# Raw-Bass fused block for eight sequences: causal attention with split-bf16 logits, two layernorms and a channel-mix FFN, software-pipelined over five engines with hand-placed semaphores

A Trainium2 kernel in raw Bass, reviewed for correctness before it was run.

## The reference

~~~python
import numpy as np
import jax
import jax.numpy as jnp
def _softmax(x, axis=-1):
    return jax.nn.softmax(x, axis=axis)
def _gelu(x):
    return jax.nn.gelu(x, approximate=True)
def _silu(x):
    return jax.nn.silu(x)
def _sigmoid(x):
    return jax.nn.sigmoid(x)
def _layernorm(x, axis=-1, eps=1e-05):
    m = jnp.mean(x, axis=axis, keepdims=True)
    v = jnp.var(x, axis=axis, keepdims=True)
    return (x - m) / jnp.sqrt(v + eps)
def _scatter_add(tgt, idx, src, axis=0):
    return tgt.at[idx].add(src)
def _segment_sum(src, seg, n):
    return jax.ops.segment_sum(src, seg, n)
kernel_name = 'mk_seq_postln_d1_jaxref_r8_047b36'
def setup_inputs(seed: int=0):
    np.random.seed(seed)
    _w = jnp.asarray
    def _L0_attn_setup():
        import jax, jax.numpy as jnp
        import numpy as np
        B, T, C = (4, 256, 128)
        NH = 16
        HS = C // NH
        key = jax.random.key(seed)
        k1, k2, k3, k4, k5 = jax.random.split(key, 5)
        s_in = 1.0 / np.sqrt(C)
        x = jax.random.normal(k1, (B, T, C), dtype=jnp.float32)
        w_attn = jax.random.normal(k2, (C, 3 * C), dtype=jnp.float32) * s_in
        b_attn = jnp.zeros((3 * C,), dtype=jnp.float32)
        w_proj = jax.random.normal(k3, (C, C), dtype=jnp.float32) * s_in
        b_proj = jnp.zeros((C,), dtype=jnp.float32)
        return {'x': x, 'w_attn': w_attn, 'b_attn': b_attn, 'w_proj': w_proj, 'b_proj': b_proj}
    _L0_attn_in = _L0_attn_setup()
    def _L0_ffn_setup():
        import jax, jax.numpy as jnp
        import numpy as np
        DIM = 128
        def _reference_tuple_inner(x, W_r, W_k, W_v, mu_r, mu_k):
            B, T, C = x.shape
            x_prev = jnp.concatenate([jnp.zeros((B, 1, C), x.dtype), x[:, :-1, :]], axis=1)
            xr = mu_r * x + (1.0 - mu_r) * x_prev
            xk = mu_k * x + (1.0 - mu_k) * x_prev
            r = jax.nn.sigmoid(jnp.einsum('btc,dc->btd', xr, W_r))
            k = jnp.einsum('btc,dc->btd', xk, W_k)
            k_act = jnp.square(jax.nn.relu(k))
            out = r * jnp.einsum('btc,dc->btd', k_act, W_v)
            new_state = x[:, -1, :]
            return (out, new_state)
        key = jax.random.key(seed)
        ks = jax.random.split(key, 6)
        B, T, C = (8, 256, DIM)
        x = jax.random.normal(ks[0], (B, T, C), dtype=jnp.float32)
        s = 1.0 / np.sqrt(C)
        W_r = jax.random.uniform(ks[1], (C, C), jnp.float32, -s, s)
        W_k = jax.random.uniform(ks[2], (C, C), jnp.float32, -s, s)
        W_v = jax.random.uniform(ks[3], (C, C), jnp.float32, -s, s)
        mu_r = jax.random.uniform(ks[4], (C,), jnp.float32)
        mu_k = jax.random.uniform(ks[5], (C,), jnp.float32)
        return {'x': x, 'W_r': W_r, 'W_k': W_k, 'W_v': W_v, 'mu_r': mu_r, 'mu_k': mu_k}
    _L0_ffn_in = _L0_ffn_setup()
    _d = {'L0_attn_x': _L0_attn_in['x'], 'L0_attn_w_attn': _L0_attn_in['w_attn'], 'L0_attn_b_attn': _L0_attn_in['b_attn'], 'L0_attn_w_proj': _L0_attn_in['w_proj'], 'L0_attn_b_proj': _L0_attn_in['b_proj'], 'L0_ffn_W_r': _L0_ffn_in['W_r'], 'L0_ffn_W_k': _L0_ffn_in['W_k'], 'L0_ffn_W_v': _L0_ffn_in['W_v'], 'L0_ffn_mu_r': _L0_ffn_in['mu_r'], 'L0_ffn_mu_k': _L0_ffn_in['mu_k']}
    _x0 = _d['L0_attn_x']
    _d['L0_attn_x'] = jax.random.normal(jax.random.fold_in(jax.random.key(seed), 1), (8, 512, 128), dtype=_x0.dtype)
    del _x0
    return _d
def reference(L0_attn_x, L0_attn_w_attn, L0_attn_b_attn, L0_attn_w_proj, L0_attn_b_proj, L0_ffn_W_r, L0_ffn_W_k, L0_ffn_W_v, L0_ffn_mu_r, L0_ffn_mu_k):
    def _L0_attn_ref(x, w_attn, b_attn, w_proj, b_proj):
        import jax, jax.numpy as jnp
        import numpy as np
        B, T, C = (4, 256, 128)
        NH = 16
        HS = C // NH
        Bsz, Tlen, Cdim = x.shape
        qkv = x @ w_attn + b_attn
        q, k, v = jnp.split(qkv, 3, axis=2)
        def heads(t):
            return t.reshape(Bsz, Tlen, NH, HS).transpose(0, 2, 1, 3)
        q, k, v = (heads(q), heads(k), heads(v))
        scale = 1.0 / np.sqrt(HS).astype(np.float32)
        att = jnp.einsum('bhqd,bhkd->bhqk', q, k) * scale
        causal = jnp.tril(jnp.ones((Tlen, Tlen), dtype=bool))
        att = jnp.where(causal, att, -jnp.inf)
        att = jax.nn.softmax(att, axis=-1)
        y = jnp.einsum('bhqk,bhkd->bhqd', att, v)
        y = y.transpose(0, 2, 1, 3).reshape(Bsz, Tlen, Cdim)
        return y @ w_proj + b_proj
    def _L0_ffn_ref(x, W_r, W_k, W_v, mu_r, mu_k):
        import jax, jax.numpy as jnp
        import numpy as np
        DIM = 128
        def _reference_tuple_inner(x, W_r, W_k, W_v, mu_r, mu_k):
            B, T, C = x.shape
            x_prev = jnp.concatenate([jnp.zeros((B, 1, C), x.dtype), x[:, :-1, :]], axis=1)
            xr = mu_r * x + (1.0 - mu_r) * x_prev
            xk = mu_k * x + (1.0 - mu_k) * x_prev
            r = jax.nn.sigmoid(jnp.einsum('btc,dc->btd', xr, W_r))
            k = jnp.einsum('btc,dc->btd', xk, W_k)
            k_act = jnp.square(jax.nn.relu(k))
            out = r * jnp.einsum('btc,dc->btd', k_act, W_v)
            new_state = x[:, -1, :]
            return (out, new_state)
        return _reference_tuple_inner(x, W_r, W_k, W_v, mu_r, mu_k)[0]
    x = L0_attn_x
    x = _layernorm(x + _L0_attn_ref(x, L0_attn_w_attn, L0_attn_b_attn, L0_attn_w_proj, L0_attn_b_proj), axis=-1)
    x = _layernorm(x + _L0_ffn_ref(x, L0_ffn_W_r, L0_ffn_W_k, L0_ffn_W_v, L0_ffn_mu_r, L0_ffn_mu_k), axis=-1)
    return x
_drawn_inputs = setup_inputs
def setup_inputs(seed=0):
    import zlib
    import numpy as np
    out = dict(_drawn_inputs(seed))
    spreads = {'L0_attn_b_attn': (0.0, 0.1), 'L0_attn_b_proj': (0.0, 0.1)}
    factors = {'L0_ffn_W_r': 3.02, 'L0_ffn_mu_r': 6.064}
    for name, (base, spread) in spreads.items():
        noise = np.random.default_rng([zlib.crc32(name.encode()), seed]).standard_normal(out[name].shape)
        drawn = base * np.exp(spread * noise) if base else spread * noise
        out[name] = jnp.asarray(drawn.astype(out[name].dtype))
    for name, factor in factors.items():
        out[name] = (out[name] * factor).astype(out[name].dtype)
    return out
~~~

## The kernel

A first version; none has passed the check yet.

The kernel runs the whole attention, layernorm, FFN, layernorm block for eight sequences as one software pipeline, with a runtime loop over sequences 2 to 5. Queries and keys are split into three bf16 parts and stacked along the contraction axis, so that one bf16 matmul gives near-fp32 logits. Two extra rows, holding the row maximum against -1, subtract the maximum inside the same matmul. Two shared PSUM banks carry all transposes and projections under counted full/read semaphores, while the other six serve maxima, exponentials and weighted values.

~~~python
from contextlib import ExitStack
import concourse.bass as bass
from concourse import mybir
F32 = mybir.dt.float32
BF16 = mybir.dt.bfloat16
U32 = mybir.dt.uint32
ALU = mybir.AluOpType
ACT = mybir.ActivationFunctionType
AX_X = mybir.AxisListType.X
P = 128
NB, T, C = 8, 512, 128
NH = 16
HD = C // NH
NT = T // P
HG = 4
SLOTS = NH // HG
SCALE = float(HD) ** -0.5
EPS = 1e-5
MASKED = -1e30
Q_PARTS = (0, 0, 0, 1, 1, 2)
K_PARTS = (0, 1, 2, 0, 1, 0)
MAX_ROW = len(Q_PARTS) * HD
VW = 32
PCOL = (0, 512, 1024, 896)
PW = 1280
EX_UNITS = 10
MX_UNITS = 12
MX_BANKS = 3
EX_BANKS = 2
SHARED_ORDER = (
    "maxT0 Y0 xT q k v "
    "maxT1 Y1 ynT proj "
    "maxT2 Y2 x1T "
    "maxT3 Y3 kT r kv"
).split()
HEAD_ORDER = "xT q k v wT bp maxT3".split()
TAIL_ORDER = "Y0 Y1 ynT proj x1T kT r kv".split()
SHARED_BANK = dict.fromkeys("maxT0 maxT1 maxT2 maxT3 xT k ynT x1T kT wT".split(), 0) | \
    dict.fromkeys("Y0 Y1 Y2 Y3 q v proj r kv bp".split(), 1)
def shared_uses():
    n, at = [0, 0], {}
    for name in HEAD_ORDER:
        n[SHARED_BANK[name]] += 1
        at[-1, name] = n[SHARED_BANK[name]]
    for b in range(NB):
        for name in SHARED_ORDER:
            prev_missing = b == 0 and name in ("Y0", "Y1", "ynT", "proj", "x1T", "kT", "r", "kv")
            next_missing = b == NB - 1 and name in ("xT", "q", "k", "v", "maxT3")
            if not (prev_missing or next_missing):
                n[SHARED_BANK[name]] += 1
                at[b, name] = n[SHARED_BANK[name]]
    for name in TAIL_ORDER:
        n[SHARED_BANK[name]] += 1
        at[NB, name] = n[SHARED_BANK[name]]
    return at
SHARED_USES = shared_uses()
LOOP_FROM, LOOP_TO = 2, 6
def shared_use(name, b):
    if isinstance(b, int):
        return SHARED_USES[b, name]
    first = SHARED_USES[LOOP_FROM, name]
    per = SHARED_USES[LOOP_FROM + 1, name] - first
    return (b - LOOP_FROM) * per + first
def wait(eng, sem, value):
    if not isinstance(value, int) or value > 0:
        eng.wait_ge(sem, value)
def wait_apart(eng, sem, value):
    wait(eng, sem, value)
    if not isinstance(value, int):
        eng.wait_ge(sem, 1)
def block_kernel(nc, x, w_attn, b_attn, w_proj, b_proj, W_r, W_k, W_v, mu_r, mu_k, out):
    with ExitStack() as ctx:
        def sb(name, shape, dt=F32):
            return ctx.enter_context(nc.sbuf_tensor(name, shape, dt))
        def sem(name):
            return ctx.enter_context(nc.semaphore(name))
        ident = sb("ident", [P, P])
        ident_b = sb("ident_b", [P, P], BF16)
        mask_b = sb("mask_b", [P, P], BF16)
        neg_one = sb("neg_one", [2 * NH, T], BF16)
        zero_b = sb("zero_b", [2 * NH, T], BF16)
        w_in = sb("w_in", [P, 3 * C])
        w_q = sb("w_q", [P, C])
        w_k = sb("w_k", [P, C])
        w_o = sb("w_o", [P, C])
        w_ffn = sb("w_ffn", [P, 3, C])
        w_ffnT = sb("w_ffnT", [P, 3, C])
        b_q = sb("b_q", [P, 1])
        b_k = sb("b_k", [P, 1])
        b_v = sb("b_v", [P, 1])
        b_v_wide = sb("b_v_wide", [P, P])
        b_o = sb("b_o", [P, C])
        b_out = sb("b_out", [P, C])
        mu = [sb(f"mu{i}", [P, 1]) for i in range(2)]
        mu_rest = [sb(f"mu_rest{i}", [P, 1]) for i in range(2)]
        exponent = sb("exponent", [P, NT])
        x_in = [sb(f"x_in{i}", [P, NT, C]) for i in range(2)]
        x_res = [sb(f"x_res{i}", [P, NT, C]) for i in range(2)]
        xT = sb("xT", [P, T])
        q_part = sb("q_part", [P, 3, T], BF16)
        k_part = sb("k_part", [P, 3, T], BF16)
        q_rest = sb("q_rest", [P, T])
        k_rest = sb("k_rest", [P, T])
        q_st = [sb(f"q_st{i}", [P, NH, T], BF16) for i in range(2)]
        k_st = [sb(f"k_st{i}", [P, NH, T], BF16) for i in range(2)]
        vals = [sb(f"vals{i}", [P, NT, NH, VW]) for i in range(2)]
        yn = sb("yn", [P, NT, C])
        ynT = sb("ynT", [P, T])
        h1 = sb("h1", [P, NT, C])
        x1 = sb("x1", [P, NT, C])
        mix_cur = [sb(f"mix_cur{i}", [P, T]) for i in range(2)]
        mix_prev = [sb(f"mix_prev{i}", [P, T]) for i in range(2)]
        mixT = [sb(f"mixT{i}", [P, T]) for i in range(2)]
        gate = sb("gate", [P, NT, C])
        relu = sb("relu", [P, T])
        kact = sb("kact", [P, T])
        gated = sb("gated", [P, NT, C])
        h2 = sb("h2", [P, NT, C])
        o_sb = sb("o_sb", [P, NT, C])
        stats = [sb(f"stats{i}", [P, NT, 6]) for i in range(2)]
        mv = [sb(f"mv{i}", [P, NT, 2]) for i in range(2)]
        var_eps = [sb(f"var_eps{i}", [P, NT]) for i in range(2)]
        rstd = [sb(f"rstd{i}", [P, NT]) for i in range(2)]
        m_max = [sb(f"m_max{i}", [P, NT, HG]) for i in range(2)]
        m_part = sb("m_part", [P, NT, 2, HG], BF16)
        m_rows = sb("m_rows", [2 * HG, T], BF16)
        probs = [sb(f"probs{i}", [P, HG, PW]) for i in range(2)]
        yT = sb("yT", [P, T])
        rden = sb("rden", [P, NT, HG])
        def bank_of(name):
            return ctx.enter_context(nc.psum_tensor(name, [P, T], F32))
        mx_ps = [bank_of(f"mx_ps{i}") for i in range(MX_BANKS)]
        ex_ps = [bank_of(f"ex_ps{i}") for i in range(EX_BANKS)]
        pv_ps = bank_of("pv_ps")
        sh_ps = [bank_of(f"sh_ps{i}") for i in range(2)]
        w_in_loaded, w_loaded = sem("w_in_loaded"), sem("w_loaded")
        b_qk_loaded, vecs_loaded = sem("b_qk_loaded"), sem("vecs_loaded")
        xin_loaded = [sem(f"xin_loaded{i}") for i in range(2)]
        xres_loaded = [sem(f"xres_loaded{i}") for i in range(2)]
        consts_g = sem("consts_g")
        consts_v = sem("consts_v")
        ones_stacked = sem("ones_stacked")
        q_stacked, k_stacked = sem("q_stacked"), sem("k_stacked")
        rows_stacked = sem("rows_stacked")
        mx_full, mx_read = sem("mx_full"), sem("mx_read")
        ex_full, exp_done = sem("ex_full"), sem("exp_done")
        m_hi, m_parts = sem("m_hi"), sem("m_parts")
        causal = sem("causal")
        pv_done, yT_done, rden_done = sem("pv_done"), sem("yT_done"), sem("rden_done")
        sh_full = [sem(f"sh_full{i}") for i in range(2)]
        sh_read = [sem(f"sh_read{i}") for i in range(2)]
        high = [sem("q_high"), sem("k_high")]
        mid = [sem("q_mid"), sem("k_mid")]
        low = [sem("q_low"), sem("k_low")]
        xres_ready = sem("xres_ready")
        bn = [sem("bn1"), sem("bn2")]
        mean_var = [sem("mean_var1"), sem("mean_var2")]
        var_ready = [sem("var_ready1"), sem("var_ready2")]
        rstd_ready = [sem("rstd_ready1"), sem("rstd_ready2")]
        x1_done, o_done, h2_done = sem("x1_done"), sem("o_done"), sem("h2_done")
        mixed = sem("mixed")
        kact_done = sem("kact_done")
        stored = sem("stored")
        x_d = x.rearrange("b (t p) c -> b p t c", p=P)
        out_d = out.rearrange("b (t p) c -> b p t c", p=P)
        Q_DMAS = 16 * (len(Q_PARTS) + 1)
        K_DMAS = 16 * len(K_PARTS)
        def fixed(b):
            return isinstance(b, int)
        def has_prev(b):
            return not fixed(b) or b >= 1
        def has_next(b):
            return not fixed(b) or b <= NB - 2
        def exists(b, g):
            return not fixed(b) or 0 <= SLOTS * b + g < NB * SLOTS
        def over_sequences(eng, body):
            for b in range(LOOP_FROM):
                body(b, b % 2)
            with eng.Fori(LOOP_FROM // 2, LOOP_TO // 2) as i:
                for par in range(2):
                    body(i * 2 + par, par)
            for b in range(LOOP_TO, NB):
                body(b, b % 2)
        def wait_full(eng, name, b):
            i = SHARED_BANK[name]
            wait(eng, sh_full[i], shared_use(name, b))
            return sh_ps[i], sh_read[i]
        def wait_read(eng, name, b):
            wait(eng, sh_read[SHARED_BANK[name]], shared_use(name, b))
        block = ctx.enter_context(nc.Block())
        @block.sync
        def _(sp):
            def stack(which, b, par):
                wait_apart(sp, exp_done, (b - 1) * (SLOTS * EX_UNITS))
                wait(sp, low[which], b + 1)
                st, part_of, sem_of = ((q_st[par], q_part, q_stacked), (k_st[par], k_part, k_stacked))[which]
                if which == 0:
                    sp.dma_start(st[MAX_ROW:MAX_ROW + 2, :, :], zero_b[:, :]).then_inc(q_stacked, 16)
                for band, part in enumerate((Q_PARTS, K_PARTS)[which]):
                    sp.dma_start(st[band * HD:(band + 1) * HD, :, :], part_of[:, part, :]).then_inc(sem_of, 16)
            def stack_maxima(b, par, g, step_b, name):
                wait_read(sp, name, step_b)
                sp.dma_start(q_st[par][MAX_ROW:MAX_ROW + 2, g * HG:(g + 1) * HG, :],
                             m_rows[:, :]).then_inc(rows_stacked, 16)
            def store(b):
                wait(sp, o_done, b * NT + NT)
                sp.dma_start(out_d[b], o_sb[:, :, :]).then_inc(stored, 16)
            sp.dma_start(x_in[0][:, :, :], x_d[0]).then_inc(xin_loaded[0], 16)
            sp.dma_start(w_in[:, :], w_attn).then_inc(w_in_loaded, 16)
            sp.dma_start(b_q[:, :], b_attn[0:C].rearrange("(h d a) -> d h a", d=HD, a=1),
                         allow_slow_non_contiguous=True).then_inc(b_qk_loaded, 16)
            sp.dma_start(b_k[:, :], b_attn[C:2 * C].rearrange("(h d a) -> d h a", d=HD, a=1),
                         allow_slow_non_contiguous=True).then_inc(b_qk_loaded, 16)
            for w, wd in enumerate((W_r, W_k, W_v)):
                sp.dma_start(w_ffn[:, w, :], wd).then_inc(w_loaded, 16)
            sp.dma_start(w_o[:, :], w_proj).then_inc(w_loaded, 16)
            sp.dma_start(b_v[:, :], b_attn[2 * C:3 * C].rearrange("(p a) -> p a", a=1)).then_inc(vecs_loaded, 16)
            sp.dma_start(b_o[:, :], b_proj.partition_broadcast(P)).then_inc(vecs_loaded, 16)
            for i, m in enumerate((mu_r, mu_k)):
                sp.dma_start(mu[i][:, :], m.rearrange("(p a) -> p a", a=1)).then_inc(vecs_loaded, 16)
            sp.wait_ge(consts_g, 5)
            sp.dma_start(k_st[0][MAX_ROW:MAX_ROW + 2, :, :], neg_one[:, :]).then_inc(ones_stacked, 16)
            sp.wait_ge(consts_v, 1)
            stack(0, 0, 0)
            stack(1, 0, 0)
            sp.dma_start(x_in[1][:, :, :], x_d[1]).then_inc(xin_loaded[1], 16)
            sp.wait_ge(consts_g, 12)
            sp.dma_start(k_st[1][MAX_ROW:MAX_ROW + 2, :, :], neg_one[:, :]).then_inc(ones_stacked, 16)
            sp.wait_ge(consts_v, 7)
            stack_maxima(0, 0, 0, -1, "maxT3")
            def body(b, par):
                for g in range(SLOTS):
                    if g == 0:
                        if not fixed(b) or b >= 2:
                            wait_read(sp, "proj", b - 1)
                        sp.dma_start(x_res[par][:, :, :], x_d[b]).then_inc(xres_loaded[par], 16)
                    if exists(b, g + 1):
                        if g < SLOTS - 1:
                            stack_maxima(b, par, g + 1, b, f"maxT{g}")
                        else:
                            stack_maxima(b + 1, 1 - par, 0, b, f"maxT{g}")
                    if g < 2 and has_next(b):
                        stack(g, b + 1, 1 - par)
                    if g == 2 and (not fixed(b) or b >= 2):
                        store(b - 2)
                    if g == 3 and (not fixed(b) or b + 2 < NB):
                        wait_read(sp, "xT", b - 1)
                        sp.dma_start(x_in[par][:, :, :], x_d[b + 2]).then_inc(xin_loaded[par], 16)
            over_sequences(sp, body)
            store(NB - 2)
            store(NB - 1)
            sp.wait_ge(stored, 16 * NB)
        @block.tensor
        def _(pe):
            mm = pe.matmul
            def bank(name, b):
                i = SHARED_BANK[name]
                wait(pe, sh_read[i], shared_use(name, b) - 1)
                return sh_ps[i], sh_full[i]
            def transpose4(name, b, src):
                ps, full = bank(name, b)
                for t in range(NT):
                    last = pe.transpose(ps[:, t * P:(t + 1) * P], src(t), ident[:, :])
                last.then_inc(full, 1)
            def product4(name, b, lhs, rhs):
                ps, full = bank(name, b)
                for t in range(NT):
                    last = mm(ps[:, t * P:(t + 1) * P], lhs[:, t * P:(t + 1) * P], rhs, start=True, stop=True)
                last.then_inc(full, 1)
            def product(name, b, lhs, rhs):
                ps, full = bank(name, b)
                mm(ps[:, :], lhs, rhs, start=True, stop=True).then_inc(full, 1)
            def x_transposed(step_b, b, par):
                wait(pe, xin_loaded[par], (b // 2 + 1) * 16 if fixed(b) else (b - par) * 8 + 16)
                transpose4("xT", step_b, lambda t: x_in[par][:, t, :])
            def queries_keys(step_b):
                wait_read(pe, "xT", step_b)
                product("q", step_b, w_q[:, :], xT[:, :])
                product("k", step_b, w_k[:, :], xT[:, :])
            def values(step_b):
                product4("v", step_b, xT, w_in[:, 2 * C:3 * C])
            def maxima(b, par, g, hh):
                if g == 0 and hh == 0:
                    wait(pe, q_stacked, b * Q_DMAS + Q_DMAS)
                    wait(pe, k_stacked, b * K_DMAS + K_DMAS)
                u0 = 6 * (hh // 2) + 2 * (hh % 2)
                units = [[(hh, 3)], [(hh, 2)]]
                if hh % 2:
                    units += [[(hh - 1, 1), (hh, 1)], [(hh - 1, 0), (hh, 0)]]
                for u, parts in enumerate(units, u0):
                    wait(pe, mx_read, b * (SLOTS * MX_UNITS) + (g * MX_UNITS + u - MX_BANKS + 1))
                    ps, at = mx_ps[u % MX_BANKS], 0
                    for h, t in parts:
                        n, hd = (t + 1) * P, g * HG + h
                        mm(ps[:, at:at + n], q_st[par][:, hd, t * P:(t + 1) * P], k_st[par][:, hd, 0:n],
                           start=True, stop=False, skip_group_check=True)
                        at += n
                        last = mm(ps[:, at - P:at], ident_b[:, :], mask_b[:, :],
                                  start=False, stop=True, skip_group_check=True)
                    last.then_inc(mx_full, 1)
            def logits(b, par, g, hh):
                if hh == 0:
                    wait(pe, rows_stacked, b * (SLOTS * 16) + (g * 16 + 16))
                units = [[(hh, 0)], [(hh, 1), (hh, 3)]]
                if hh % 2:
                    units.append([(hh - 1, 2), (hh, 2)])
                for u, parts in enumerate(units, 5 * (hh // 2) + 2 * (hh % 2)):
                    wait(pe, exp_done, b * (SLOTS * EX_UNITS) + (g * EX_UNITS + u - EX_BANKS + 1))
                    ps, at = ex_ps[u % EX_BANKS], 0
                    for h, t in parts:
                        n, hd = T - t * P, g * HG + h
                        last = mm(ps[:, at:at + n], k_st[par][:, hd, t * P:(t + 1) * P], q_st[par][:, hd, t * P:T],
                                  start=True, stop=True)
                        at += n
                    last.then_inc(ex_full, 1)
            def max_transposed(name, step_b, b, g):
                wait(pe, m_parts, b * SLOTS + (g + 1))
                ps, full = bank(name, step_b)
                for t in range(NT):
                    last = mm(ps[0:2 * HG, t * P:(t + 1) * P], m_part[:, t, :, :], ident_b[:, :],
                              start=True, stop=True)
                last.then_inc(full, 1)
            def weighted_values(b, par, g, t):
                if t == 0:
                    wait(pe, causal, b * (SLOTS * 2 * NT) + (g + 1) * (2 * NT))
                    wait(pe, yT_done, b * SLOTS + g)
                if g == 0 and t == 0:
                    wait_read(pe, "v", b - 1)
                for h in range(HG):
                    last = mm(pv_ps[h * VW:(h + 1) * VW, t * P:T], vals[par][:, t, g * HG + h, :],
                              probs[g % 2][:, h, PCOL[t]:PCOL[t] + T - t * P],
                              start=(t == 0), stop=(t == NT - 1), skip_group_check=True)
                if t == NT - 1:
                    last.then_inc(pv_done, 1)
            def back_to_rows(name, step_b, b, g):
                wait(pe, yT_done, b * SLOTS + (g + 1))
                transpose4(name, step_b, lambda t: yT[:, t * P:(t + 1) * P])
            def attention_transposed(step_b):
                wait_read(pe, "Y1", step_b)
                transpose4("ynT", step_b, lambda t: yn[:, t, :])
            def project(step_b):
                wait_read(pe, "ynT", step_b)
                product4("proj", step_b, ynT, w_o[:, :])
            def x1_transposed(step_b, b):
                wait(pe, x1_done, b * NT + NT)
                transpose4("x1T", step_b, lambda t: x1[:, t, :])
            def ffn_in(step_b, b):
                wait(pe, mixed, b * 2 + 2)
                product("kT", step_b, w_ffnT[:, 1, :], mixT[1][:, :])
                product4("r", step_b, mixT[0], w_ffnT[:, 0, :])
            def ffn_out(step_b, b):
                wait(pe, kact_done, b + 1)
                product4("kv", step_b, kact, w_ffnT[:, 2, :])
            pe.wait_ge(consts_g, 2)
            x_transposed(-1, 0, 0)
            pe.wait_ge(consts_v, 3)
            queries_keys(-1)
            values(-1)
            pe.wait_ge(w_loaded, 64)
            ps, full = bank("wT", -1)
            for w in range(3):
                last = pe.transpose(ps[:, w * P:(w + 1) * P], w_ffn[:, w, :], ident[:, :])
            last.then_inc(full, 1)
            pe.wait_ge(consts_v, 4)
            ps, full = bank("bp", -1)
            mm(ps[:, 0:C], b_v_wide[:, :], w_o[:, :], start=True, stop=True).then_inc(full, 1)
            pe.wait_ge(consts_g, 9)
            pe.wait_ge(ones_stacked, 16)
            for hh in range(HG):
                maxima(0, 0, 0, hh)
            for hh in range(HG):
                maxima(0, 0, 1, hh)
                if hh == 0:
                    max_transposed("maxT3", -1, 0, 0)
            pe.wait_ge(ones_stacked, 32)
            def body(b, par):
                for g in range(SLOTS):
                    for hh in range(HG):
                        logits(b, par, g, hh)
                        if hh == 0 and exists(b, g + 1):
                            max_transposed(f"maxT{g}", b, b, g + 1)
                        if exists(b, g + 2):
                            if g < 2:
                                maxima(b, par, g + 2, hh)
                            else:
                                maxima(b + 1, 1 - par, g - 2, hh)
                        if exists(b, g - 1):
                            if g:
                                weighted_values(b, par, g - 1, hh)
                            else:
                                weighted_values(b - 1, 1 - par, SLOTS - 1, hh)
                        if hh == 1 and exists(b, g - 2):
                            back_to_rows(f"Y{g}", b, b, g - 2)
                        if g == 0 and has_next(b):
                            if hh == 1:
                                x_transposed(b, b + 1, 1 - par)
                            elif hh == 2:
                                queries_keys(b)
                            elif hh == 3:
                                values(b)
                        if has_prev(b):
                            if (g, hh) == (1, 2):
                                attention_transposed(b)
                            elif (g, hh) == (1, 3):
                                project(b)
                            elif (g, hh) == (2, 2):
                                x1_transposed(b, b - 1)
                            elif (g, hh) == (3, 2):
                                ffn_in(b, b - 1)
                            elif (g, hh) == (3, 3):
                                ffn_out(b, b - 1)
            over_sequences(pe, body)
            last_b = NB - 1
            back_to_rows("Y0", NB, last_b, SLOTS - 2)
            for t in range(NT):
                weighted_values(last_b, last_b % 2, SLOTS - 1, t)
            back_to_rows("Y1", NB, last_b, SLOTS - 1)
            attention_transposed(NB)
            project(NB)
            x1_transposed(NB, last_b)
            ffn_in(NB, last_b)
            ffn_out(NB, last_b)
        @block.scalar
        def _(act):
            def copy(name, b, dst, cols=T):
                ps, read = wait_full(act, name, b)
                act.activation(dst, ps[0:dst.shape[0], 0:cols], ACT.Copy).then_inc(read, 1)
            def exps(b, g, hh):
                if hh == 0:
                    wait(act, pv_done, b * SLOTS + (g - 1))
                pr = probs[g % 2]
                to = [pr[:, hh, 0:T], pr[:, hh, T:2 * T]]
                if hh % 2:
                    to.append(pr[:, hh - 1:hh + 1, 2 * T:PW])
                for u, dst in enumerate(to, 5 * (hh // 2) + 2 * (hh % 2)):
                    wait(act, ex_full, b * (SLOTS * EX_UNITS) + (g * EX_UNITS + u + 1))
                    src = ex_ps[u % EX_BANKS][:, :]
                    if u % 5 == 4:
                        src = src.rearrange("p (h q) -> p h q", h=2)
                    act.activation(dst, src, ACT.Exp, scale=SCALE).then_inc(exp_done, 1)
            def max_rows(name, step_b, n):
                wait(act, rows_stacked, n * 16)
                copy(name, step_b, m_rows[:, :])
            def sums(b, g):
                wait(act, pv_done, b * SLOTS + (g + 1))
                act.activation(yT[:, :], pv_ps[:, :], ACT.Copy).then_inc(yT_done, 1)
            def highs(step_b, b):
                for i, (name, part, bias) in enumerate((("q", q_part, b_q), ("k", k_part, b_k))):
                    wait(act, (q_stacked, k_stacked)[i], b * (Q_DMAS, K_DMAS)[i])
                    ps, _ = wait_full(act, name, step_b)
                    act.activation(part[:, 0, :], ps[:, :], ACT.Identity, bias=bias[:, 0:1]).then_inc(high[i], 1)
            def mids(step_b, b):
                for i, (name, part, rest) in enumerate((("q", q_part, q_rest), ("k", k_part, k_rest))):
                    wait_read(act, name, step_b)
                    act.activation(part[:, 1, :], rest[:, :], ACT.Copy).then_inc(mid[i], 1)
            def values(step_b, b, par):
                wait(act, pv_done, b * SLOTS - SLOTS)
                ps, read = wait_full(act, "v", step_b)
                act.activation(vals[par][:, :, :, 0:HD], ps[:, :].rearrange("p (t h d) -> p t h d", t=NT, h=NH),
                               ACT.Copy).then_inc(read, 1)
            def shares(step_b, b):
                wait(act, mixed, b * 2)
                ps, read = wait_full(act, "x1T", step_b)
                for i in range(2):
                    act.activation(mix_cur[i][:, :], ps[:, :], ACT.Copy, scale=mu[i][:, 0:1])
                for i in range(2):
                    last = act.activation(mix_prev[i][:, 1:T], ps[:, 0:T - 1], ACT.Copy, scale=mu_rest[i][:, 0:1])
                last.then_inc(read, 1)
            def ffn_nonlinear(step_b):
                ps, read = wait_full(act, "kT", step_b)
                act.activation(relu[:, :], ps[:, :], ACT.Relu).then_inc(read, 1)
                ps, read = wait_full(act, "r", step_b)
                act.activation(gate[:, :, :], ps[:, :].rearrange("p (t c) -> p t c", t=NT), ACT.Tanh, scale=0.5
                               ).then_inc(read, 1)
            copy("xT", -1, xT[:, :])
            act.wait_ge(b_qk_loaded, 32)
            highs(-1, 0)
            mids(-1, 0)
            act.wait_ge(consts_g, 11)
            values(-1, 0, 0)
            copy("wT", -1, w_ffnT[:, :, :].rearrange("p w c -> p (w c)"), 3 * C)
            max_rows("maxT3", -1, 0)
            act.wait_ge(consts_g, 14)
            act.wait_ge(consts_v, 6)
            def body(b, par):
                for g in range(SLOTS):
                    for hh in range(HG):
                        exps(b, g, hh)
                        if hh == 0:
                            if exists(b, g - 2):
                                if exists(b, g - 3):
                                    if g:
                                        wait_read(act, f"Y{g - 1}", b)
                                    else:
                                        wait_read(act, "Y3", b - 1)
                                sums(b, g - 2)
                            if exists(b, g + 1):
                                max_rows(f"maxT{g}", b, b * SLOTS + (g + 1))
                        if g == 0 and has_next(b):
                            if hh == 1:
                                copy("xT", b, xT[:, :])
                            elif hh == 2:
                                highs(b, b + 1)
                            elif hh == 3:
                                mids(b, b + 1)
                                values(b, b + 1, 1 - par)
                        if has_prev(b):
                            if (g, hh) == (1, 2):
                                copy("ynT", b, ynT[:, :])
                            elif (g, hh) == (2, 2):
                                shares(b, b - 1)
                            elif (g, hh) == (3, 2):
                                ffn_nonlinear(b)
            over_sequences(act, body)
            last_b = NB - 1
            wait_read(act, "Y3", last_b)
            sums(last_b, SLOTS - 2)
            wait_read(act, "Y0", NB)
            sums(last_b, SLOTS - 1)
            copy("ynT", NB, ynT[:, :])
            shares(NB, last_b)
            ffn_nonlinear(NB)
        @block.vector
        def _(dve):
            def reduce_maxima(b, g, hh):
                m = m_max[g % 2]
                to = [(m[:, 3, hh:hh + 1], 4 * P, 1), (m[:, 2, hh:hh + 1], 3 * P, 1)]
                if hh % 2:
                    to += [(m[:, t, hh - 1:hh + 1], (t + 1) * P, 2) for t in (1, 0)]
                for u, (dst, n, heads) in enumerate(to, 6 * (hh // 2) + 2 * (hh % 2)):
                    wait(dve, mx_full, b * (SLOTS * MX_UNITS) + (g * MX_UNITS + u + 1))
                    src = mx_ps[u % MX_BANKS][:, 0:n * heads].rearrange("p (h k) -> p h k", h=heads)
                    dve.tensor_reduce(dst, src, AX_X, ALU.max).then_inc(mx_read, 1)
            def max_parts(b, g, before, before_b):
                s, m = b * SLOTS + g, m_max[g % 2]
                wait(dve, mx_read, b * (SLOTS * MX_UNITS) + (g + 1) * MX_UNITS)
                if before:
                    wait_full(dve, before, before_b)
                dve.tensor_copy(m_part[:, :, 0, :], m[:, :, :]).then_inc(m_hi, 1)
                wait(dve, m_hi, s + 1)
                dve.tensor_tensor(m_part[:, :, 1, :], m[:, :, :], m_part[:, :, 0, :], ALU.subtract).then_inc(m_parts, 1)
            def rests(step_b, b):
                for i, (name, part, rest, bias) in enumerate((("q", q_part, q_rest, b_q), ("k", k_part, k_rest, b_k))):
                    wait(dve, high[i], b + 1)
                    wait(dve, low[i], b)
                    ps, read = wait_full(dve, name, step_b)
                    dve.scalar_tensor_tensor(out=rest[:, :], in0=ps[:, :], scalar=bias[:, 0:1], in1=part[:, 0, :],
                                             op0=ALU.add, op1=ALU.subtract).then_inc(read, 1)
            def normalise(name, step_b, b, g):
                ps, read = wait_full(dve, name, step_b)
                y = ps[:, :].rearrange("p (t h w) -> p t h w", t=NT, h=HG)
                dve.reciprocal(rden[:, :, :], y[:, :, :, HD]).then_inc(rden_done, 1)
                wait(dve, rden_done, b * SLOTS + (g + 1))
                if g == 0 and has_prev(b):
                    wait_full(dve, "ynT", step_b)
                dst = yn[:, :, g * HG * HD:(g + 1) * HG * HD].rearrange("p t (h d) -> p t h d", h=HG)
                dve.tensor_tensor(dst, y[:, :, :, 0:HD], rden[:, :, :].unsqueeze(3).to_broadcast([P, NT, HG, HD]),
                                  ALU.mult).then_inc(read, 1)
            def statistics(i, b, src):
                wait(dve, rstd_ready[i], b)
                for t in range(NT):
                    dve.bn_stats(stats[i][:, t, :], src[:, t, :]).then_inc(bn[i], 1)
                for t in range(NT):
                    wait_apart(dve, bn[i], b * NT + (t + 1))
                    dve.bn_aggr(mv[i][:, t, :], stats[i][:, t, :]).then_inc(mean_var[i], 1)
            def normed(i, b, src, dst, done):
                wait(dve, rstd_ready[i], b + 1)
                for t in range(NT):
                    dve.tensor_scalar(dst[:, t, :], src[:, t, :], mv[i][:, t, 0:1], rstd[i][:, t:t + 1],
                                      ALU.subtract, ALU.mult).then_inc(done, 1)
            def attention_added(step_b, b, par):
                wait(dve, xres_ready, b + 1)
                wait(dve, x1_done, b * NT)
                ps, read = wait_full(dve, "proj", step_b)
                dve.tensor_tensor(h1[:, :, :], ps[:, :].rearrange("p (t c) -> p t c", t=NT), x_res[par][:, :, :],
                                  ALU.add).then_inc(read, 1)
                wait_read(dve, "proj", step_b)
                statistics(0, b, h1)
            def attention_normed(step_b, b):
                wait(dve, h2_done, b)
                normed(0, b, h1, x1, x1_done)
            def ffn_added(step_b, b):
                wait(dve, o_done, b * NT)
                ps, read = wait_full(dve, "kv", step_b)
                wait_read(dve, "r", step_b)
                dve.scalar_tensor_tensor(out=gated[:, :, :], in0=gate[:, :, :], scalar=1.0,
                                         in1=ps[:, :].rearrange("p (t c) -> p t c", t=NT),
                                         op0=ALU.add, op1=ALU.mult).then_inc(read, 1)
                wait_read(dve, "kv", step_b)
                dve.scalar_tensor_tensor(out=h2[:, :, :], in0=gated[:, :, :], scalar=0.5, in1=x1[:, :, :],
                                         op0=ALU.mult, op1=ALU.add).then_inc(h2_done, 1)
                wait(dve, h2_done, b + 1)
                statistics(1, b, h2)
            def ffn_normed(b):
                wait(dve, stored, b * 16)
                normed(1, b, h2, o_sb, o_done)
            dve.memset(q_st[0][:, :, :].bitcast(U32), 0).then_inc(consts_v, 1)
            dve.wait_ge(w_in_loaded, 16)
            for i, w in enumerate((w_q, w_k)):
                dve.tensor_copy(w[:, :].rearrange("p (d h) -> p d h", d=HD),
                                w_in[:, i * C:(i + 1) * C].rearrange("p (h d) -> p d h", d=HD)).then_inc(consts_v, 1)
            dve.wait_ge(vecs_loaded, 64)
            dve.tensor_copy(b_v_wide[:, :], b_v[:, 0:1].to_broadcast([P, P])).then_inc(consts_v, 1)
            for i in range(2):
                dve.tensor_scalar(mu_rest[i][:, :], mu[i][:, :], -1.0, 1.0, ALU.mult, ALU.add).then_inc(consts_v, 1)
            dve.wait_ge(b_qk_loaded, 32)
            rests(-1, 0)
            dve.memset(q_st[1][:, :, :].bitcast(U32), 0).then_inc(consts_v, 1)
            ps, read = wait_full(dve, "bp", -1)
            dve.tensor_tensor(b_out[:, :], ps[:, 0:C], b_o[:, :], ALU.add).then_inc(read, 1)
            for g in range(2):
                for hh in range(HG):
                    reduce_maxima(0, g, hh)
                max_parts(0, g, "maxT3" if g else None, -1)
            def body(b, par):
                for g in range(SLOTS):
                    for hh in range(HG):
                        if exists(b, g + 2):
                            if g < 2:
                                reduce_maxima(b, g + 2, hh)
                            else:
                                reduce_maxima(b + 1, g - 2, hh)
                        if hh == 1 and exists(b, g - 2):
                            if g < 2:
                                normalise(f"Y{g}", b, b - 1, g + 2)
                            else:
                                normalise(f"Y{g}", b, b, g - 2)
                        if (g, hh) == (0, 2) and has_next(b):
                            rests(b, b + 1)
                        if not fixed(b) or b >= 2:
                            if (g, hh) == (0, 0):
                                ffn_added(b - 1, b - 2)
                            elif (g, hh) == (0, 1):
                                ffn_normed(b - 2)
                        if has_prev(b):
                            if (g, hh) == (2, 0):
                                attention_added(b, b - 1, 1 - par)
                            elif (g, hh) == (2, 1):
                                attention_normed(b, b - 1)
                    if exists(b, g + 2):
                        if g < 2:
                            max_parts(b, g + 2, f"maxT{g}", b)
                        else:
                            max_parts(b + 1, g - 2, f"maxT{g}", b)
            over_sequences(dve, body)
            last_b = NB - 1
            ffn_added(last_b, last_b - 1)
            ffn_normed(last_b - 1)
            normalise("Y0", NB, last_b, SLOTS - 2)
            normalise("Y1", NB, last_b, SLOTS - 1)
            attention_added(NB, last_b, last_b % 2)
            attention_normed(NB, last_b)
            ffn_added(NB, last_b)
            ffn_normed(last_b)
        @block.gpsimd
        def _(pool):
            def zero_behind(b, g, pair):
                wait_apart(pool, exp_done, b * (SLOTS * EX_UNITS) + (g * EX_UNITS + 5 * pair + 5))
                for t in range(NT):
                    blocks = probs[g % 2][:, 2 * pair:2 * pair + 2, PCOL[t]:PCOL[t] + P]
                    pool.affine_select(out=blocks, in_=blocks, compare_op=ALU.is_ge, fill=0.0, base=0,
                                       pattern=[[0, 2], [1, P]], channel_multiplier=-1).then_inc(causal, 1)
            def lows(b):
                for i, (part, rest) in enumerate(((q_part, q_rest), (k_part, k_rest))):
                    wait(pool, mid[i], b + 1)
                    pool.tensor_tensor(part[:, 2, :], rest[:, :], part[:, 1, :], ALU.subtract).then_inc(low[i], 1)
            def residual_biased(b, par):
                wait(pool, xres_loaded[par], (b // 2 + 1) * 16 if fixed(b) else (b - par) * 8 + 16)
                pool.tensor_tensor(x_res[par][:, :, :], x_res[par][:, :, :],
                                   b_out[:, :].unsqueeze(1).to_broadcast([P, NT, C]), ALU.add).then_inc(xres_ready, 1)
            def deviations(i, b):
                wait(pool, mean_var[i], b * NT + NT)
                wait_apart(pool, (x1_done, o_done)[i], b * NT)
                pool.tensor_scalar(var_eps[i][:, :], mv[i][:, :, 1], EPS, None, ALU.add).then_inc(var_ready[i], 1)
                wait(pool, var_ready[i], b + 1)
                pool.tensor_tensor(rstd[i][:, :], var_eps[i][:, :], exponent[:, :], ALU.pow).then_inc(rstd_ready[i], 1)
            def mix(step_b, b):
                wait_read(pool, "x1T", step_b)
                if has_prev(b):
                    wait_full(pool, "r", step_b - 1)
                for i in range(2):
                    pool.tensor_tensor(mixT[i][:, :], mix_cur[i][:, :], mix_prev[i][:, :], ALU.add).then_inc(mixed, 1)
            def squares(step_b):
                wait_read(pool, "kT", step_b)
                pool.tensor_tensor(kact[:, :], relu[:, :], relu[:, :], ALU.mult).then_inc(kact_done, 1)
            pool.memset(ident[:, :], 0.0).then_inc(consts_g, 1)
            pool.wait_ge(consts_g, 1)
            pool.affine_select(out=ident[:, :], in_=ident[:, :], compare_op=ALU.not_equal, fill=1.0, base=0,
                               pattern=[[-1, P]], channel_multiplier=1).then_inc(consts_g, 1)
            pool.memset(neg_one[:, :], -1.0).then_inc(consts_g, 1)
            pool.memset(zero_b[:, :], 0.0).then_inc(consts_g, 1)
            pool.memset(k_st[0][:, :, :].bitcast(U32), 0).then_inc(consts_g, 1)
            pool.memset(ident_b[:, :], 0.0).then_inc(consts_g, 1)
            pool.wait_ge(consts_g, 6)
            pool.affine_select(out=ident_b[:, :], in_=ident_b[:, :], compare_op=ALU.not_equal, fill=1.0, base=0,
                               pattern=[[-1, P]], channel_multiplier=1).then_inc(consts_g, 1)
            pool.memset(mask_b[:, :], 0.0).then_inc(consts_g, 1)
            pool.wait_ge(consts_g, 8)
            pool.affine_select(out=mask_b[:, :], in_=mask_b[:, :], compare_op=ALU.is_ge, fill=MASKED, base=0,
                               pattern=[[-1, P]], channel_multiplier=1).then_inc(consts_g, 1)
            pool.memset(vals[0][:, :, :, :], 0.0).then_inc(consts_g, 1)
            pool.wait_ge(consts_g, 10)
            pool.memset(vals[0][:, :, :, HD:HD + 1], 1.0).then_inc(consts_g, 1)
            lows(0)
            pool.memset(k_st[1][:, :, :].bitcast(U32), 0).then_inc(consts_g, 1)
            pool.memset(vals[1][:, :, :, :], 0.0).then_inc(consts_g, 1)
            pool.wait_ge(consts_g, 13)
            pool.memset(vals[1][:, :, :, HD:HD + 1], 1.0).then_inc(consts_g, 1)
            pool.memset(exponent[:, :], -0.5).then_inc(consts_g, 1)
            for i in range(2):
                pool.memset(mix_prev[i][:, 0:1], 0.0).then_inc(consts_g, 1)
            pool.wait_ge(consts_g, 17)
            wait_read(pool, "bp", -1)
            def body(b, par):
                for g in range(SLOTS):
                    if (g, has_prev(b)) == (2, True):
                        deviations(0, b - 1)
                    if g == 0 and (not fixed(b) or b >= 2):
                        deviations(1, b - 2)
                    zero_behind(b, g, 0)
                    if g == 0 and has_next(b):
                        lows(b + 1)
                    if g == 1:
                        residual_biased(b, par)
                    if (g, has_prev(b)) == (3, True):
                        squares(b)
                    zero_behind(b, g, 1)
                    if (g, has_prev(b)) == (2, True):
                        mix(b, b - 1)
            over_sequences(pool, body)
            last_b = NB - 1
            deviations(1, last_b - 1)
            deviations(0, last_b)
            mix(NB, last_b)
            squares(NB)
            deviations(1, last_b)
_INS = ["L0_attn_x", "L0_attn_w_attn", "L0_attn_b_attn", "L0_attn_w_proj", "L0_attn_b_proj",
        "L0_ffn_W_r", "L0_ffn_W_k", "L0_ffn_W_v", "L0_ffn_mu_r", "L0_ffn_mu_k"]
def kernel(**inputs):
    import numpy as _np
    import concourse.bacc as _bacc
    from concourse import mybir as _mybir
    from concourse.bass_utils import run_bass_kernel_spmd as _run
    nc = _bacc.Bacc("TRN2", target_bir_lowering=False, num_devices=1)
    arrays, args = {}, []
    for name in _INS:
        a = _np.ascontiguousarray(inputs[name])
        arrays[f"in_{name}_dram"] = a
        args.append(nc.dram_tensor(f"in_{name}_dram", a.shape, _mybir.dt.from_np(a.dtype), kind="ExternalInput").ap())
    shape = inputs["L0_attn_x"].shape
    args.append(nc.dram_tensor("out_0_dram", shape, _mybir.dt.float32, kind="ExternalOutput").ap())
    block_kernel(nc, *args)
    r = _run(nc, [arrays], core_ids=[0])
    return r.results[0]["out_0_dram"]
~~~

## The check

The check is the build for the chip, then a run in the instruction-level simulator with its race detector on. The run must end, and the outputs must be finite and agree with the reference within bounds. The ways it can end:

A. it passes
B. a data race: two accesses to the same memory (SBUF, PSUM or DRAM) that nothing orders, a PSUM bank conflict among them
C. a semaphore race: a wait that different increments can meet, or an increment or clear that is not ordered with a wait and can change what the wait sees
D. deadlock or hang: instructions wait on each other for ever, whether the build finds the cycle, the simulator stops, or the run times out
E. NaN or inf turns up in an output or on the way
F. wrong values: finite, but they differ from the reference by more than the check allows
G. a read of memory that was never written or still holds another tile's data, or an access out of bounds
H. the build refuses the kernel: no space, an operand or instruction that the hardware rules do not allow, or a check of the builder such as low-precision accumulation
I. the chip stops the program with an error

## The review, before the run

**Space.** PSUM uses 3+2+1+2 = 8 banks. SBUF comes to about 190 KiB per partition, under the 208 KiB usable.

**Shared banks.** The PE issue order (maxT0 Y0 xT q k v, maxT1 Y1 ynT proj, maxT2 Y2 x1T, maxT3 Y3 kT r kv) equals `SHARED_ORDER`. Head, tail, `prev_missing` and `next_missing` match the guards. A full step makes nine uses of each bank, so the linear form in `shared_use` holds for symbolic b, and for b-1 = 1. Each use gets one read increment. For q and k only `rests` increments, after ScalarE's `high`.

**Ring counts.** Logit unit n waits for `exp_done` n-1 over two banks. Maxima unit n waits for `mx_read` n-2 over three. Ten and twelve units per group keep the bank indices aligned. Each `ex_ps` unit fills all 512 columns (512, 384+128 or 256+256), and `PCOL` agrees with the exp destinations.

**Reuse, closed:**
- `probs` by `pv_done`, `pv_ps` by `yT_done`, and `yT` by the previous Y read.
- `m_part` by the `maxT` full count, and `m_rows` by `rows_stacked`.
- `q_part`/`k_part` by `q_stacked`/`k_stacked`, and `q_rest`/`k_rest` by `low`.
- `q_st`/`k_st` by `exp_done`, and `vals` by `pv_done`.
- `mixT` by the previous r, `relu`/`kact`/`gate` through PE order, and `o_sb` by `stored`.
- Same-engine read-after-write on VectorE and GpSimd has its own waits (`m_hi`, `rden_done`, `bn`, `var_ready`).

**Deadlock.** Tracing (b,0) to (b,3) with SP blocked in `stack` until `lows(b+1)` finds no cycle. The next group's maxima rows are issued before that block. The tail also drains.

**Numerics and initialisation.** Masked exponentials stay finite and are zeroed afterwards. The value bias is folded through `w_o`. Sigmoid is written as 0.5(tanh(r/2)+1). Rows 50–127 of the stacks are zeroed. Accumulation in `pv_ps` is separate for each 32-partition quadrant.

**DMA semaphores.** The DMA engines page of the Trainium skill says that a completion counts up by engine, and that two DMAs in flight on one semaphore can jointly meet a wait meant for the first. Most uses here are safe:
- `w_loaded`, `b_qk_loaded` and `vecs_loaded` are awaited at their full totals.
- `xin_loaded` and `xres_loaded` have one semaphore per slot.
- A new batch on `q_stacked`, `k_stacked`, `rows_stacked` or `stored` starts only after the last one is known complete.

`ones_stacked` is the exception and the least trusted place. SP issues the `k_st[0]` copy with `.then_inc(ones_stacked, 16)`. After `sp.wait_ge(consts_g, 12)` it issues the `k_st[1]` copy on the same semaphore.

PE first executes `pe.wait_ge(ones_stacked, 16)` and only later `pe.wait_ge(ones_stacked, 32)`. Between the two issues SP waits on `consts_v`, `low[0]`, `low[1]` and `consts_g`. These lead back through `lows(0)`, `mids`, `rests`, `highs` and the q/k matmuls. None of them waits on `ones_stacked`, so nothing proves the first copy landed before the second was issued.

Nor is PE's wait for 16 ordered before the second issue: `consts_g` 12 needs only the q/k work, which precedes that wait on PE. The threshold 16 can therefore be met by the second copy, or by a mix such as 8+8. By this wait alone, `maxima(0, 0, 0, hh)` would then read rows 48–49 of `k_st[0]` without proof that they were written.

In a normal timeline the first copy finishes long before, so values would be right. A detector that orders increments would still object. It would stay quiet only if it treats DMAs of one queue as completing in order. Two semaphores, or one wait for 32, would close this.

**Build risks left.** DMAs join `[8,16,512]` with `[128,512]`, the `maxT` stationary operand is 3-D, and a column tile starts at partition 96. Each looks deliberate and plausible.

Chances: A 29%, B 6%, C 46%, D 3%, E 1%, F 3%, G 2%, H 9%, I 1%.

Forecast: C

## The result

The version failed with a semaphore race.

~~~text
SemaphoreRace: SP (I-84) increments semaphore 110:ones_stacked from 16 to 32 and is not ordered after PE (I-364)'s wait for it >= 16, which can be met by SP (I-65) (incremented it to 16) and also by this update: on hardware the wait may pass after either.
~~~

## The repair

A later version passed the same check. Against the failing version:

~~~diff
--- before.py
+++ after.py
@@ -64,10 +64,10 @@
 def wait(eng, sem, value):
     if not isinstance(value, int) or value > 0:
         eng.wait_ge(sem, value)
-def wait_apart(eng, sem, value):
+def wait_apart(eng, sem, value, passed):
     wait(eng, sem, value)
     if not isinstance(value, int):
-        eng.wait_ge(sem, 1)
+        eng.sem_inc(passed, 1)
 def block_kernel(nc, x, w_attn, b_attn, w_proj, b_proj, W_r, W_k, W_v, mu_r, mu_k, out):
     with ExitStack() as ctx:
         def sb(name, shape, dt=F32):
@@ -139,7 +139,7 @@
         xres_loaded = [sem(f"xres_loaded{i}") for i in range(2)]
         consts_g = sem("consts_g")
         consts_v = sem("consts_v")
-        ones_stacked = sem("ones_stacked")
+        ones_stacked = [sem(f"ones_stacked{i}") for i in range(2)]
         q_stacked, k_stacked = sem("q_stacked"), sem("k_stacked")
         rows_stacked = sem("rows_stacked")
         mx_full, mx_read = sem("mx_full"), sem("mx_read")
@@ -161,6 +161,7 @@
         mixed = sem("mixed")
         kact_done = sem("kact_done")
         stored = sem("stored")
+        passed_v, passed_g, passed_s = sem("passed_v"), sem("passed_g"), sem("passed_s")
         x_d = x.rearrange("b (t p) c -> b p t c", p=P)
         out_d = out.rearrange("b (t p) c -> b p t c", p=P)
         Q_DMAS = 16 * (len(Q_PARTS) + 1)
@@ -191,7 +192,7 @@
         @block.sync
         def _(sp):
             def stack(which, b, par):
-                wait_apart(sp, exp_done, (b - 1) * (SLOTS * EX_UNITS))
+                wait_apart(sp, exp_done, (b - 1) * (SLOTS * EX_UNITS), passed_s)
                 wait(sp, low[which], b + 1)
                 st, part_of, sem_of = ((q_st[par], q_part, q_stacked), (k_st[par], k_part, k_stacked))[which]
                 if which == 0:
@@ -219,13 +220,13 @@
             for i, m in enumerate((mu_r, mu_k)):
                 sp.dma_start(mu[i][:, :], m.rearrange("(p a) -> p a", a=1)).then_inc(vecs_loaded, 16)
             sp.wait_ge(consts_g, 5)
-            sp.dma_start(k_st[0][MAX_ROW:MAX_ROW + 2, :, :], neg_one[:, :]).then_inc(ones_stacked, 16)
+            sp.dma_start(k_st[0][MAX_ROW:MAX_ROW + 2, :, :], neg_one[:, :]).then_inc(ones_stacked[0], 16)
             sp.wait_ge(consts_v, 1)
             stack(0, 0, 0)
             stack(1, 0, 0)
             sp.dma_start(x_in[1][:, :, :], x_d[1]).then_inc(xin_loaded[1], 16)
             sp.wait_ge(consts_g, 12)
-            sp.dma_start(k_st[1][MAX_ROW:MAX_ROW + 2, :, :], neg_one[:, :]).then_inc(ones_stacked, 16)
+            sp.dma_start(k_st[1][MAX_ROW:MAX_ROW + 2, :, :], neg_one[:, :]).then_inc(ones_stacked[1], 16)
             sp.wait_ge(consts_v, 7)
             stack_maxima(0, 0, 0, -1, "maxT3")
             def body(b, par):
@@ -365,14 +366,14 @@
             ps, full = bank("bp", -1)
             mm(ps[:, 0:C], b_v_wide[:, :], w_o[:, :], start=True, stop=True).then_inc(full, 1)
             pe.wait_ge(consts_g, 9)
-            pe.wait_ge(ones_stacked, 16)
+            pe.wait_ge(ones_stacked[0], 16)
             for hh in range(HG):
                 maxima(0, 0, 0, hh)
             for hh in range(HG):
                 maxima(0, 0, 1, hh)
                 if hh == 0:
                     max_transposed("maxT3", -1, 0, 0)
-            pe.wait_ge(ones_stacked, 32)
+            pe.wait_ge(ones_stacked[1], 16)
             def body(b, par):
                 for g in range(SLOTS):
                     for hh in range(HG):
@@ -560,8 +561,8 @@
                 wait(dve, rstd_ready[i], b)
                 for t in range(NT):
                     dve.bn_stats(stats[i][:, t, :], src[:, t, :]).then_inc(bn[i], 1)
+                wait_apart(dve, bn[i], b * NT + NT, passed_v)
                 for t in range(NT):
-                    wait_apart(dve, bn[i], b * NT + (t + 1))
                     dve.bn_aggr(mv[i][:, t, :], stats[i][:, t, :]).then_inc(mean_var[i], 1)
             def normed(i, b, src, dst, done):
                 wait(dve, rstd_ready[i], b + 1)
@@ -655,7 +656,7 @@
         @block.gpsimd
         def _(pool):
             def zero_behind(b, g, pair):
-                wait_apart(pool, exp_done, b * (SLOTS * EX_UNITS) + (g * EX_UNITS + 5 * pair + 5))
+                wait_apart(pool, exp_done, b * (SLOTS * EX_UNITS) + (g * EX_UNITS + 5 * pair + 5), passed_g)
                 for t in range(NT):
                     blocks = probs[g % 2][:, 2 * pair:2 * pair + 2, PCOL[t]:PCOL[t] + P]
                     pool.affine_select(out=blocks, in_=blocks, compare_op=ALU.is_ge, fill=0.0, base=0,
@@ -670,7 +671,7 @@
                                    b_out[:, :].unsqueeze(1).to_broadcast([P, NT, C]), ALU.add).then_inc(xres_ready, 1)
             def deviations(i, b):
                 wait(pool, mean_var[i], b * NT + NT)
-                wait_apart(pool, (x1_done, o_done)[i], b * NT)
+                wait_apart(pool, (x1_done, o_done)[i], b * NT, passed_g)
                 pool.tensor_scalar(var_eps[i][:, :], mv[i][:, :, 1], EPS, None, ALU.add).then_inc(var_ready[i], 1)
                 wait(pool, var_ready[i], b + 1)
                 pool.tensor_tensor(rstd[i][:, :], var_eps[i][:, :], exponent[:, :], ALU.pow).then_inc(rstd_ready[i], 1)
~~~

## Why

**The lines.** SP fills the max rows of both key stacks under one semaphore. The first copy is `sp.dma_start(k_st[0][MAX_ROW:MAX_ROW + 2, :, :], neg_one[:, :]).then_inc(ones_stacked, 16)`. The second has the same form for `k_st[1]`, after `sp.wait_ge(consts_g, 12)`. PE runs `pe.wait_ge(ones_stacked, 16)` before `maxima(0, 0, 0, hh)`, and `pe.wait_ge(ones_stacked, 32)` before its body.

**The message.** By its values, I-65 is the first copy, I-84 the second, and I-364 PE's wait for 16. In the simulated run the first copy did bring the count to 16 and the second did bring it to 32. The objection is that nothing forces PE's wait to pass before the second copy adds its share.

For that, SP would need, before the second copy, a wait that depends on something PE does after its wait for 16. Between the copies SP waits for `consts_v` 1, both `low` semaphores and `consts_g` 12.
- `consts_g` 12 is the memset of `k_st[1]`, which the pool issues after `lows(0)`.
- `lows(0)` follows `mids`, `rests` and `highs`, which need from PE only its first x transpose and its q and k products.
- All of that stands earlier on PE than `pe.wait_ge(ones_stacked, 16)`.

SP also does not wait for the first copy to land before it issues the second. The Trainium skill's page "DMA: Bandwidth & Descriptors" says that the engines of a DMA raise its semaphore separately, so two DMAs in flight can jointly meet a threshold meant for one. Issue from the same engine does not remove this. The final wait for 32 is sound, since it is the total of both copies.

**The repair.** `ones_stacked = [sem(f"ones_stacked{i}") for i in range(2)]`, the two `then_inc` targets and PE's two waits on `[0]` and `[1]` at 16 remove the fault. Each semaphore now has one producer and one full count, so no other update can satisfy the wait. This is a cure and not a silenced check: PE's wait now proves that the `k_st[0]` copy landed.

**Unrelated lines.** The `wait_apart` change replaces an extra `eng.wait_ge(sem, 1)` by `eng.sem_inc(passed, 1)`, and only where the value is symbolic. With its callers and `passed_v`, `passed_g` and `passed_s`, it touches neither copy. Moving the `bn` wait ahead of the `bn_aggr` loop does not touch them either.

**Not settled.** The evidence does not show whether the semaphore split alone would pass, nor what fault, if any, the other edits answered. A single wait for 32 before the first maxima should also remove this ambiguity, since 32 is the full total, and should not hang, because the second copy does not depend on the maxima (not run).

## On a chip

The early wait is possible on a chip by the rule on the page "DMA: Bandwidth & Descriptors", but by the code it should not change the result here. The maxima between the two waits multiply rows 48–49 of `k_st[0]`, which hold 0 from the memset or -1 from the copy, by rows of `q_st[0]` that `zero_b` has set to zero, and the logits come only after the sound wait for 32. No chip run is shown.

## The review in hindsight

The forecast was right and named the semaphore, the copies and the wait that the tool reported. The deciding step was asking what orders PE's wait before the second increment, and following `consts_g` 12 back: "`consts_g` 12 needs only the q/k work, which precedes that wait on PE." The check did not stay quiet over two copies from one queue: its message asks that the second increment be ordered after PE's wait, and does not say what it assumes about the order in which the two copies complete.

Two details were loose. "a mix such as 8+8" does not fit these copies if their patterns are carried as written: the slowest dimensions are 2 and 32, so two engines carry each copy. The sequencer then posts 14 at issue, and 14+14 already exceeds 16 with no data landed.

The review also said that the maxima would read rows "without proof that they were written" without following the product. Those rows had been zeroed under `consts_g` 5, and at that point they meet zero rows of `q_st[0]`, so even an early pass leaves the maxima unchanged.

## What to carry to other kernels

When one semaphore collects completions from several DMAs, look at every wait below the final total. Such a wait proves that the earlier DMA landed only if the later DMA is issued after that wait has passed, or after the earlier DMA is known to be complete; the message of this check names the first of these. Issue order on one engine and a benign order in the run do not supply this. Where nothing supplies it, give each DMA that is awaited separately its own semaphore, or wait only for the full total.
